# A change to a kernel

A Trainium2 kernel in raw Bass. Each change is traced through the code before it is run; then its result is given, and at the end why.

## The inputs

From the reference program:

~~~python
kernel_name = 'mk_decoder_postln_d1_seqx_r4_24ba00'
~~~

The reference program's inputs, by name, type and shape:

~~~text
x: float32 [8, 256, 256]
ctx_1024: float32 [8, 256, 256]
L0_attn_W_kv: float32 [256, 64]
L0_attn_g_kv: float32 [64]
L0_attn_W_kdec: float32 [64, 256]
L0_attn_W_vdec: float32 [64, 256]
L0_attn_W_q: float32 [256, 128]
L0_attn_W_qdec: float32 [128, 256]
L0_attn_W_krope: float32 [256, 512]
L0_attn_W_qrope: float32 [128, 512]
L0_attn_W_o: float32 [256, 256]
L0_xattn_W: float32 [256, 256]
L0_xattn_b: float32 [256]
L0_ffn_Wg: float32 [256, 8]
L0_ffn_bg: float32 [8]
L0_ffn_W1: float32 [8, 256, 1024]
L0_ffn_b1: float32 [8, 1024]
L0_ffn_W2: float32 [8, 1024, 256]
L0_ffn_b2: float32 [8, 256]
~~~

## The kernel

This version passes the check below. Parts that the changes do not touch are left out, as marked.

~~~python
import concourse.bass as bass
from concourse import mybir
from collections import Counter
from contextlib import ExitStack
F32 = mybir.dt.float32
F16 = mybir.dt.float16
BF16 = mybir.dt.bfloat16
I32 = mybir.dt.int32
ACT = mybir.ActivationFunctionType
ALU = mybir.AluOpType
AX = mybir.AxisListType
P = 128
B, T, D = 8, 256, 256
TT = T // P
DC = D // P
H = 16
HD = D // H
RD = 32
QK = 64
KVR, QR = 64, 128
E, F = 8, 1024
EW = 2 * D * F // P
PIECE = F
PIECES = EW // PIECE
EARLY = 4
FC = F // P
NT = B * TT
TOK = B * T
N_TILES = (2 * TOK + E * (P - 1)) // P
ROWS = TOK + P
W_SCALE = 64.0
RMS_EPS, LN_EPS = 1e-6, 1e-5
SELF_SCALE = float(HD + RD) ** -0.5
CROSS_SCALE = float(HD) ** -0.5
C_COS = 0
C_SIN = C_COS + T
C_ID = C_SIN + T
C_REV = C_ID + P
C_CNT = C_REV + E
C_LT = C_CNT + NT
C_TILE = C_LT + E * E
C_LANE = C_TILE + N_TILES
C_TOK1 = C_LANE + P
C_DUMMY = C_TOK1 + NT
C_EP = C_DUMMY + 1
C_E16 = C_EP + E
C_RP = C_E16 + E
C_ALL = C_RP + 1
M_QUERY = 0
M_KEY = M_QUERY + P
M_HALF = M_KEY + P
M_UP = M_HALF + 2 * P
M_ALL = M_UP + P
UNITS = {
# ... lines 55 to 67 left out
TENSOR_ORDER = """
# ... lines 69 to 95 left out
SCALAR_ORDER = """
# ... lines 97 to 117 left out
VECTOR_ORDER = """
# ... lines 119 to 137 left out
GPSIMD_ORDER = """
# ... lines 139 to 147 left out
SYNC_ORDER = """
# ... lines 149 to 159 left out
SCORE_PAIRS = """
# ... lines 161 to 164 left out
SWAPS = 4
LAST = [(0, 2), (2, 6), (6, 10), (10, 14), (14, 16)]
SEEN, FIRST = 5, 11
GATE = [(0, 0, SEEN * TT), (1, SEEN * TT, NT)]
LATE = [(5, 0), (5, 1), (5, 2), (5, 3), (6, 0), (6, 1), (4, 0), (4, 1), (4, 2), (4, 3), (7, 3), (6, 2), (6, 3), (7, 0), (7, 1), (7, 2)]
def pairs_in_turn():
    uses = [x for x in order(TENSOR_ORDER) if x[0] in ("self_max", "cross_max", "stack", "self_exp", "cross_exp")]
    return {use: int(bit) for use, bit in zip(uses, SCORE_PAIRS.replace("\n", ""))}
def order(text):
    for token in text.split():
        name, batch = token.split(".")
        unit, k = (name, 0) if name in UNITS else (name[:-1], int(name[-1]))
        yield UNITS[unit], k, int(batch)
def decoder_layer(nc, x, ctx_in, w_kv, g_kv, w_q, wq_content, wq_rope, wk_content, wk_rope, wv, wo, wx,
                  x_by_feature, xb, wg, bg, w_exp, b1t, b2, table, masks, out, x2_rows, acc_rows):
    stack = ExitStack()
    with stack:
        def sb(name, shape, dt=F32):
            return stack.enter_context(nc.sbuf_tensor(name, shape, dt))
        def sem(name):
            return stack.enter_context(nc.semaphore(name))
        tab = sb("tab", [P, C_ALL])
        ident = tab[:, C_ID:C_ID + P]
# ... lines 188 to 194 left out
        W_KV, W_Q, W_QR = 0, DC * KVR, DC * (KVR + QR)
        W_KR = W_QR + H * RD
        W_QC = W_KR + DC * H * RD
        W_KC = W_QC + H * HD
        W_V = W_KC + H * HD
        W_ALL = W_V + D
# ... lines 201 to 209 left out
        EW2, W2_AT = 2 * EW, 2 * DC * F
        w_sb = sb("w_sb", [P, E * EW2], F16)
        tail = w_sb[:, EARLY * EW2:E * EW2].bitcast(F32)
        def piece_parts(e, j):
            if j < DC:
                return [w_sb[:, bass.ds(e * EW2 + (a * DC * F + j * F), F)] for a in range(2)]
            at = e * EW2 + (W2_AT + (j - DC) * 2 * PIECE)
            both = w_sb[:, bass.ds(at, 2 * PIECE)].rearrange("p (f a d) -> p f a d", a=2, d=D)
            return [both[:, :, a, :] for a in range(2)]
        def staged(stage, j):
            return stage if j < DC else stage.rearrange("p (f d) -> p f d", d=D)
# ... lines 221 to 280 left out
        slot_w = sb("slot_w", [P, N_TILES])
        slot_t = [sb(f"slot_t{i}", [P, N_TILES]) for i in range(3)]
# ... lines 283 to 287 left out
        xg = [x_sb[:, i, :] for i in range(2)]
        xparts = xT[0][:, :].bitcast(F16).rearrange("p (u k c t) -> p u k c t", u=2, k=2, c=DC)
        xh = [xparts[:, i, 0, :, :] for i in range(2)]
        xl = [xparts[:, i, 1, :, :] for i in range(2)]
        act = probs[:, 0:4, :].rearrange("p a n -> p (a n)").rearrange("p (u f t) -> p u f t", u=2, f=FC)
        ah = wp[:, 0:2 * FC * P].rearrange("p (u f t) -> p u f t", u=2, f=FC)
        al = wp[:, 2 * FC * P:4 * FC * P].rearrange("p (u f t) -> p u f t", u=2, f=FC)
        yb = [x1[:, i, :] for i in range(2)]
        fin = w_sb[:, 0:NT * D * 2].bitcast(F32).rearrange("p (t d) -> p t d", d=D)
        fsmall = x2T[:, :, :].rearrange("p c t -> p (c t)")
        fst = fsmall[:, 0:NT * 6].rearrange("p (t s) -> p t s", s=6)
        fmv = fsmall[:, NT * 6:NT * 8].rearrange("p (t s) -> p t s", s=2)
        frs, fnb = fsmall[:, NT * 8:NT * 9], fsmall[:, NT * 9:NT * 10]
        W_RAW = [[(W_KV, W_QR, P)], [(W_QR, W_QC, P)], [(W_QC, W_KC, P), (W_KC, W_ALL, KVR)]]
        raw_xc, raw_cont = tail[:, 11264:11264 + W_QC], tail[:, 8192:8192 + W_ALL - W_QC]
        raw_masks = probs[:, :, :].rearrange("p a n -> p (a n)")[:, 0:M_ALL]
        ps_p = [stack.enter_context(nc.psum_tensor(f"scores{i}", [P, 2, 512], F32)) for i in range(2)]
        ps_x = [stack.enter_context(nc.psum_tensor(f"bank{i}", [P, 512], F32)) for i in range(4)]
        bank = [ps_p[i][:, j, :] for i in range(2) for j in range(2)] + [a[:, :] for a in ps_x]
        pair = pairs_in_turn()
        ps_kvT, ps_v = ps_x[1], ps_x[3]
        ps_ct = [ps_x[i] for i in (2, 3)]
        ps_rank = [ps_x[3], bank[1]]
        ps_slots = [ps_x[3][:, 0:2 * P], bank[1][:, T:T + 2 * P]]
        ps_fin = [ps_x[3], bank[1]]
        ps_kv, ps_q = ps_x[1], ps_x[1]
        ps_qk = [ps_x[i] for i in (2, 1)]
        ps_max = [ps_x[i] for i in (0, 2)]
        ps_o = [[ps_x[i] for i in (0, 2)], [ps_x[i] for i in (1, 0)]]
# ... lines 317 to 357 left out
        pe_xc, a_xc = sem("pe_stacks_transposed"), sem("stacks_ready")
        v_x2 = sem("x2_ready")
        x2_st = [sem(f"x2_stored{i}") for i in range(2)]
        pe_x2T, a_x2T = sem("pe_x2_transposed"), sem("x2T_ready")
        pe_lg, v_lg = sem("pe_logits"), sem("logits_ready")
        v_var0, p_rs0 = sem("kv_variance_ready"), sem("kv_root_ready")
        v_var = [sem(f"variance_ready{i}") for i in range(2)]
        p_rs = [sem(f"inverse_root_ready{i}") for i in range(2)]
        v_varf, p_rsf = sem("final_variance_ready"), sem("final_root_ready")
        v_ch = sem("vector_chain")
        b2_ld = sem("b2_loaded")
        v_rl, a_re, v_m, v_ms = sem("shifted_logits"), sem("gate_exp"), sem("choices_ready"), sem("choices_summed")
        pe_rank, v_key, v_oh, a_oh, pe_slot = sem("pe_ranks"), sem("slots_known"), sem("onehots_ready"), sem("slot_values_ready"), sem("pe_slots")
        v_S, v_sel, pe_fin = sem("slots_kept"), sem("tiles_selected"), sem("pe_slot_table")
        v_te, v_rows = sem("tile_experts_ready"), sem("slot_rows_ready")
        g_ld = [sem(f"slots_gathered{i}") for i in range(2)]
        pe_ft, a_xh, v_xl = sem("pe_slots_transposed"), sem("slots_high"), sem("slots_low")
        pe_h, a_g = sem("pe_hidden"), sem("hidden_act")
        v_ah, v_al = sem("hidden_high"), sem("hidden_low")
        pe_y, v_yt, v_y = sem("pe_expert_out"), sem("expert_biased"), sem("expert_weighted")
        sc_st = sem("scatter_added")
        f_ld = [sem(f"sums_loaded{i}") for i in range(len(LAST))]
        v_nb, v_f, a_f, f_st = sem("final_shift_ready"), sem("final_ready"), sem("final_ready_scalar"), sem("out_stored")
        def raw(at, n, rows=P):
            return raw_xc[0:rows, at:at + n] if at < W_QC else raw_cont[0:rows, at - W_QC:at - W_QC + n]
# ... lines 383 to 406 left out
        def piece(k, b):
            n = 4 * b + k
            stage = (wstage_early, wstage_late)[n >= EARLY * PIECES][k % 2]
            e, j = divmod(n, PIECES) if n < EARLY * PIECES else LATE[n - EARLY * PIECES]
            return n, stage, (n // 2 + 1) * 16, e, j
        block = stack.enter_context(nc.Block())
        @block.sync
        def _(sp):
            for u, k, b in order(SYNC_ORDER):
# ... lines 416 to 421 left out
                elif u == "load_constants":
                    for dst, src in const_loads[k]:
                        sp.dma_start(dst, src).then_inc((r_ld + [t_ld, c_ld])[k], 16)
                    if k == 4:
                        sp.wait_ge(c_ms, 1)
                        sp.dma_start(x2_rows[TOK:ROWS, :], oP[0][:, 0, :]).then_inc(z_st, 16)
                        sp.dma_start(acc_rows[TOK:ROWS, :], oP[0][:, 0, :]).then_inc(z_st, 16)
                elif u == "move_rope":
                    sp.wait_ge(p_qkl, b * 4 + k // 2 + 1)
# ... lines 431 to 456 left out
                        sp.wait_ge(w_lo[k % 2], n // 2)
                    if n >= EARLY * PIECES and k % 2:
                        sp.wait_ge(pe_qk, B * 4)
                        sp.wait_ge(pe_ct, B * 2)
                        sp.wait_ge(pe_v, B)
                    sp.dma_start(stage.unsqueeze(1), w_pieces[:, e * PIECES + j:e * PIECES + j + 1, :]).then_inc(w_ld[k % 2], 16)
            sp.wait_ge(pe_n1[0], B)
            sp.wait_ge(pe_n1[1], B)
            sp.dma_start(b2_sb, b2.rearrange("e d -> (e d)").partition_broadcast(P)).then_inc(b2_ld, 16)
            sp.wait_ge(sc_st, 16 * N_TILES)
            for k, (t0, t1) in enumerate(LAST):
                sp.dma_start(fin[:, t0:t1, :], acc_st_rows[:, t0:t1, :]).then_inc(f_ld[k], 16)
            for k, (t0, t1) in enumerate(LAST):
                sp.wait_ge(a_f, k + 1)
                if k == len(LAST) - 1:
                    sp.wait_ge(v_f, 1)
                sp.dma_start(out_rows[:, t0:t1, :], fin[:, t0:t1, :]).then_inc(f_st, 16)
            sp.wait_ge(f_st, 16 * len(LAST))
        @block.gpsimd
        def _(pool):
            nc.gpsimd.memset(minus_half[:, :], -0.5)
            nc.gpsimd.memset(oP[0][:, 0, :], 0.0)
            nc.gpsimd.memset(x1s[:, :, :, 3 * HD:], 0.0)
            nc.gpsimd.memset(cs[:, :, :, 3 * HD:], 0.0)
            nc.gpsimd.memset(v_sb[:, :, :, :], 1.0)
            nc.gpsimd.memset(c_sb[:, :, :, :], 1.0).then_inc(c_ms, 1)
            def gather(n):
                if n >= 2:
                    pool.wait_ge(pe_ft, n - 1)
                nc.gpsimd.indirect_dma_start(
                    out=xg[n % 2], out_offset=None, in_=x2_rows[0:SEEN * T, :] if n < FIRST else x2_rows[:, :],
                    in_offset=bass.IndirectOffsetOnAxis(ap=slot_row[:, n:n + 1], axis=0)).then_inc(g_ld[n % 2], 16)
            def inverse_root(value, have, n, done):
                pool.wait_ge(have, n)
                nc.gpsimd.tensor_tensor(value, value, minus_half[:, 0:value.shape[1]], ALU.pow).then_inc(done, 1)
            for u, k, b in order(GPSIMD_ORDER):
                if u == "split_low":
                    n, stage, _, e, j = piece(k, b)
                    pool.wait_ge(w_hi, n + 1)
                    hi, lo = piece_parts(e, j)
                    raw_piece = staged(stage, j)
                    nc.gpsimd.tensor_scalar(raw_piece, raw_piece, W_SCALE, None, ALU.mult).then_inc(p_ws, 1)
                    pool.wait_ge(p_ws, n // 2 + 1)
                    nc.gpsimd.tensor_tensor(lo, raw_piece, hi, ALU.subtract).then_inc(w_lo[k % 2], 1)
                elif u == "x_low":
                    pool.wait_ge(a_xT, b + 1)
                    nc.gpsimd.tensor_tensor(xTl[b % 2], x_sb[:, :, :], xTh[b % 2], ALU.subtract).then_inc(p_xT, 1)
                elif u == "latents_root":
                    inverse_root(rs[:, :], v_var0, b + 1, p_rs0)
                elif u == "rotate":
                    if b == 0 and k == 0:
                        pool.wait_ge(t_ld, 32)
                    pool.wait_ge(v_sw, b * 4 + k + 1)
                    nc.gpsimd.tensor_tensor(
                        swap[k][:, :, :], swap[k][:, :, :],
                        tab[:, C_SIN:C_SIN + T].unsqueeze(1).broadcast_to([P, 2, T]), ALU.mult).then_inc(p_sin, 1)
                elif u == "add":
                    pool.wait_ge(p_sin, b * 4 + k + 1)
                    nc.gpsimd.tensor_tensor(rope[:, k, :, :], rope[:, k, :, :], swap[k][:, :, :], ALU.add).then_inc(p_qk, 1)
                elif u == "low":
                    pool.wait_ge(a_qkh, b * 4 + k + 1)
                    nc.gpsimd.tensor_tensor(rope16[:, k, 1, :], rope[:, k, :, :].rearrange("p a t -> p (a t)"), rope16[:, k, 0, :],
                                            ALU.subtract).then_inc(p_qkl, 1)
                elif u == "self_root":
                    inverse_root(rstd[0][:, :], v_var[0], b + 1, p_rs[0])
                elif u == "cross_root":
                    inverse_root(rstd[1][:, :], v_var[1], b + 1, p_rs[1])
                elif u == "self_scale":
                    pool.wait_ge(v_x1, b + 1)
                    pool.wait_ge(a_x1h, b + 1)
                    nc.gpsimd.tensor_tensor(
                        x1s[:, :, :, HD:2 * HD].rearrange("p t h d -> p (t h) d"),
                        x1[:, :, :].rearrange("p t (h d) -> p (t h) d", d=HD),
                        x1s[:, :, :, 0:HD].rearrange("p t h d -> p (t h) d"), ALU.subtract).then_inc(p_x1l, 1)
                elif u == "context":
                    pool.wait_ge(a_ch, b + 1)
                    nc.gpsimd.tensor_tensor(
                        cs[:, :, :, 2 * HD:3 * HD].rearrange("p t h d -> p (t h) d"),
                        ctx_raw[:, :, :].rearrange("p t (h d) -> p (t h) d", d=HD),
                        cs[:, :, :, 0:HD].rearrange("p t h d -> p (t h) d"), ALU.subtract).then_inc(p_cl, 1)
                elif u == "gather_first":
                    pool.wait_ge(v_rows, 1)
                    pool.wait_ge(x2_st[0], 32 * SEEN)
                    pool.wait_ge(z_st, 32)
                    gather(0)
                    gather(1)
                elif u == "keep":
                    if b == 0:
                        pool.wait_ge(c_ld, 16 * len(const_loads[4]))
                    pool.wait_ge(v_x1, b + 1)
                    if b:
                        pool.wait_ge(v_r[1], b)
                    nc.gpsimd.tensor_tensor(x1_prev[:, :, :], x1[:, :, :], xb_sb[:, :].unsqueeze(1).broadcast_to([P, TT, D]),
                                            ALU.add).then_inc(p_prev, 1)
            def scatter(n):
                pool.wait_ge(v_y, n + 1)
                if n:
                    pool.wait_ge(sc_st, 16 * n)
                nc.gpsimd.indirect_dma_start(
                    out=acc_rows[:, :], out_offset=bass.IndirectOffsetOnAxis(ap=slot_row[:, n:n + 1], axis=0),
                    in_=yb[n % 2], in_offset=None, compute_op=ALU.add).then_inc(sc_st, 16)
            AHEAD = 4
            pool.wait_ge(x2_st[1], 32 * (B - SEEN))
            for n in range(2, AHEAD):
                gather(n)
            for n in range(N_TILES):
                if n + AHEAD - 1 == FIRST:
                    pool.wait_ge(v_rows, 2)
                if n and n + AHEAD - 1 < N_TILES:
                    gather(n + AHEAD - 1)
                scatter(n)
            pool.wait_ge(sc_st, 16 * N_TILES)
            for k, (t0, t1) in enumerate(LAST):
                inverse_root(frs[:, t0:t1], v_varf, k + 1, p_rsf)
        @block.scalar
        def _(act_e):
            act_e.wait_ge(c_ms, 1)
            def by_head(a):
                return a.rearrange("p t (h d) -> p (t h) d", d=HD)
            def part(a, n):
                return a[:, :, :, n * HD:(n + 1) * HD].rearrange("p t h d -> p (t h) d")
            def slots_high(n, u, source):
                act_e.wait_ge(pe_ft, n + 1)
                nc.scalar.activation(xh[u].rearrange("p c t -> p (c t)"), source[:, 0:D], ACT.Copy).then_inc(a_xh, 1)
            def gate_exp(g, t0, t1):
                act_e.wait_ge(v_rl, g + 1)
                nc.scalar.activation(exps[:, t0:t1, :], shift[:, t0:t1, :], ACT.Exp).then_inc(a_re, 1)
            def gate_values(t):
                act_e.wait_ge(v_oh, t + 1)
                nc.scalar.activation(oh_vals[:, t % 2, :, 0, :], oh_row[:, t % 2, :, :], ACT.Identity,
                                     scale=tab[:, C_TOK1 + t:C_TOK1 + t + 1])
                for c in range(2):
                    last = nc.scalar.activation(oh_vals[:, t % 2, c, 1, :], oh_row[:, t % 2, c, :], ACT.Identity,
                                                scale=rs1[:, 4 + c, t:t + 1])
                last.then_inc(a_oh, 1)
            done = Counter()
            for u, k, b in order(SCALAR_ORDER):
                if u == "projections_high":
                    act_e.wait_ge(r_ld[k], 16 * len(const_loads[k]))
                    for at, end, rows in W_RAW[k]:
                        last = nc.scalar.activation(wph[0:rows, at:end], raw(at, end - at, rows), ACT.Copy, scale=W_SCALE)
# ... lines 598 to 603 left out
                elif u == "content":
                    act_e.wait_ge(pe_ct, b * 2 + k + 1)
                    if b:
                        for i in range(4 * k, 4 * k + 4):
                            act_e.wait_ge(c_mv[i], b * 16)
                    nc.scalar.activation(cont16[:, k, 0, :], ps_ct[k][:, :], ACT.Copy, scale=1.0 / W_SCALE).then_inc(a_ct, 1)
                elif u == "kv_squares":
                    act_e.wait_ge(pe_qkv, b + 1)
# ... lines 612 to 616 left out
                elif u == "q_latents":
                    act_e.wait_ge(pe_qkv, b + 1)
                    if b:
                        act_e.wait_ge(pe_qk, b * 4)
                        act_e.wait_ge(pe_ct, b * 2)
                    nc.scalar.activation(qch[:, :], ps_q[:, 128:128 + T], ACT.Copy, scale=1.0 / W_SCALE).then_inc(a_qc, 1)
                elif u == "values":
                    act_e.wait_ge(pe_v, b + 1)
                    if b:
                        act_e.wait_ge(pe_pv[0], b * 4)
                    nc.scalar.activation(part(v_sb, 0), ps_v[:, :].rearrange("p (s d) -> p s d", d=HD), ACT.Copy,
                                         scale=1.0 / W_SCALE).then_inc(a_v, 1)
                elif u == "cast":
                    act_e.wait_ge(p_qk, b * 4 + k + 1)
# ... lines 631 to 674 left out
                elif u == "split_high":
# ... lines 676 to 694 left out
                    if n >= EARLY * PIECES + 15:
                        act_e.wait_ge(pe_pv[1], B * 4)
                    nc.scalar.activation(piece_parts(e, j)[0], staged(stage, j), ACT.Copy, scale=W_SCALE).then_inc(w_hi, 1)
                elif u in ("self_pv", "cross_pv"):
                    a = 0 if u == "self_pv" else 1
# ... lines 700 to 726 left out
            def hidden(n, u, e, half):
                act_e.wait_ge(pe_h, n * 2 + half + 1)
                for f in range(4 * half, 4 * half + 4):
                    last = nc.scalar.activation(
                        act[:, u, f, :], bank[2 + 2 * u + half][:, (f % 4) * P:(f % 4 + 1) * P], ACT.Gelu,
                        bias=b1_sb[:, bass.ds(e * FC + f, 1)], scale=1.0 / W_SCALE)
                last.then_inc(a_g, 1)
            def tile(n, u, split, following=True):
                e = act_e.value_load(tile_e[0:1, bass.ds(n, 1)], min_val=0, max_val=E - 1)
                if split is not None:
                    act_e.wait_ge(v_al, split)
                hidden(n, u, e, 0)
                if following:
                    slots_high(n + 1, 1 - u, bank[0])
                hidden(n, u, e, 1)
# ... lines 742 to 744 left out
                if n in (2, 3, 4):
                    gate_values(GATE[1][1] + 2 * (n - 2))
                    gate_values(GATE[1][1] + 2 * (n - 2) + 1)
            act_e.wait_ge(v_te, 2)
            with act_e.Fori(0, (N_TILES - 2 - FIRST) // 2) as j:
                for u in range(2):
                    tile(j * 2 + FIRST + u, (1 + u) % 2, j * 4 + 2 * u + 2 * (FIRST - 1))
            tile(N_TILES - 2, 1, 2 * (N_TILES - 3))
            tile(N_TILES - 1, 0, 2 * (N_TILES - 2), False)
            for k, (t0, t1) in enumerate(LAST):
                act_e.wait_ge(v_nb, k + 1)
                for t in range(t0, t1 - (k == len(LAST) - 1)):
                    last = nc.scalar.activation(fin[:, t, :], fin[:, t, :], ACT.Identity, bias=fnb[:, t:t + 1], scale=frs[:, t:t + 1])
                last.then_inc(a_f, 1)
        @block.vector
        def _(dve):
            chain = {"n": 0}
            def link(ins, plain=False):
                chain["n"] += 1
                ins.then_inc(v_ch, 1)
                dve.wait_ge(v_ch, chain["n"])
                if plain:
                    nc.vector.memset(spare[:, 0:1], 0.0)
# ... lines 768 to 771 left out
            def layer_norm(x, a):
                for t in range(TT):
                    last = nc.vector.bn_stats(stats[a][:, t, :], x[:, t, :])
                link(last, plain=True)
                for t in range(TT):
                    last = nc.vector.bn_aggr(mv[a][:, t, :], stats[a][:, t, :])
                link(last)
                nc.vector.tensor_scalar(rstd[a][:, :], mv[a][:, :, 1], LN_EPS, None, ALU.add).then_inc(v_var[a], 1)
            def layer_norm_scale(x, a, b, ready):
                dve.wait_ge(p_rs[a], b + 1)
                for t in range(TT):
                    last = nc.vector.tensor_scalar(x[:, t, :], x[:, t, :], mv[a][:, t, 0:1], rstd[a][:, t:t + 1],
                                                   ALU.subtract, ALU.mult)
                last.then_inc(ready, 1)
# ... lines 786 to 800 left out
            def max_transposed(a, b):
                dve.wait_ge(pe_mT[a], b + 1)
                if b:
                    dve.wait_ge(pe_t[a], b * (H // 2))
                nc.vector.tensor_copy(mT[a][:, :], ps_max[a][:, 0:T // 2].bitcast(BF16)).then_inc(v_mT[a], 1)
            def over_e(a):
                return a.unsqueeze(2).broadcast_to([P, a.shape[1], E])
            def low_slots(n, u, source):
                dve.wait_ge(a_xh, n + 1)
                nc.vector.tensor_tensor(xl[u].rearrange("p c t -> p (c t)"), source[:, 0:D],
                                        xh[u].rearrange("p c t -> p (c t)"), ALU.subtract).then_inc(v_xl, 1)
            def gate_shift(g, t0, t1):
                at = slice(t0, t1)
                link(nc.vector.tensor_reduce(rs1[:, 0, at], logits[:, at, :], axis=AX.X, op=ALU.max))
                nc.vector.tensor_tensor(shift[:, at, :], logits[:, at, :], over_e(rs1[:, 0, at]), ALU.subtract).then_inc(v_rl, 1)
            def gate_choose(g, t0, t1):
                at = slice(t0, t1)
                dve.wait_ge(a_re, g + 1)
# ... lines 819 to 837 left out
                link(nc.vector.tensor_tensor(rs1[:, 4:6, at], rs1[:, 2:4, at], rs1[:, 6:7, at].broadcast_to([P, 2, t1 - t0]), ALU.mult))
            def gate_slots(g, t0, t1):
                at, n = slice(t0, t1), t1 - t0
                dve.wait_ge(pe_rank, g + 1)
# ... lines 842 to 857 left out
            def gate_onehots(t):
                if t >= 2:
                    dve.wait_ge(pe_slot, 2 * (t - 1))
                lanes = tab[:, C_LANE:C_LANE + P].unsqueeze(1).broadcast_to([P, 2, P])
                for o, i in ((oh_lane, 2), (oh_row, 0)):
                    last = nc.vector.tensor_tensor(o[:, t % 2, :, :], lanes,
                                                   rs1[:, i:i + 2, t].unsqueeze(2).broadcast_to([P, 2, P]), ALU.is_equal)
                last.then_inc(v_oh, 1)
            def count_tiles(count, tiles, scratch):
                over = scratch[:, 0:E * NT].rearrange("p (e k) -> p e k", e=E)
                link(nc.vector.tensor_tensor(over, count[:, :].unsqueeze(2).broadcast_to([P, E, NT]),
                                             tab[:, C_CNT:C_CNT + NT].unsqueeze(1).broadcast_to([P, E, NT]), ALU.is_gt))
                link(nc.vector.tensor_reduce(tiles[:, :], over, axis=AX.X, op=ALU.add))
            def tiles_before(start, tiles, scratch):
                earlier = scratch[:, 0:E * E].rearrange("p (e k) -> p e k", e=E)
                link(nc.vector.tensor_tensor(earlier, tiles[:, :].unsqueeze(1).broadcast_to([P, E, E]),
                                             tab[:, C_LT:C_LT + E * E].rearrange("p (e k) -> p e k", e=E), ALU.mult))
                link(nc.vector.tensor_reduce(start[:, :], earlier, axis=AX.X, op=ALU.add))
            def tile_choice(i0, i1, start, tiles, scratch):
                n = i1 - i0
                nc.vector.tensor_scalar(slot_t[2][:, i0:i1], tab[:, C_TILE:C_TILE + n], own[:, 3:4], None, ALU.is_equal).then_inc(v_sel, 1)
                link(nc.vector.tensor_tensor(start[:, :], start[:, :], tiles[:, :], ALU.add))
                past = scratch[:, 0:n * E].rearrange("p (i e) -> p i e", e=E)
                link(nc.vector.tensor_tensor(past, tab[:, C_TILE:C_TILE + n].unsqueeze(2).broadcast_to([P, n, E]),
                                             start[:, :].unsqueeze(1).broadcast_to([P, n, E]), ALU.is_ge))
                link(nc.vector.tensor_reduce(slot_t[0][:, i0:i1], past, axis=AX.X, op=ALU.add))
                nc.vector.tensor_scalar(tile_e[:, i0:i1], slot_t[0][:, i0:i1], float(E - 1), None, ALU.min).then_inc(v_te, 1)
# ... lines 885 to 1059 left out
            def gate_late_rows():
                dve.wait_ge(pe_fin, 2)
                at, n = slice(FIRST, N_TILES), N_TILES - FIRST
                link(nc.vector.tensor_copy(slot_t[0][:, at], ps_fin[1][:, 0:n]))
                link(nc.vector.tensor_copy(slot_w[:, at], ps_fin[1][:, n:2 * n]))
                link(nc.vector.tensor_scalar(slot_t[1][:, at], slot_t[0][:, at], 0.0, tab[:, C_DUMMY:C_DUMMY + 1],
                                             ALU.is_equal, ALU.mult))
                link(nc.vector.tensor_tensor(slot_t[0][:, at], slot_t[0][:, at], slot_t[1][:, at], ALU.add))
                nc.vector.tensor_scalar(slot_row[:, at], slot_t[0][:, at], -1.0, None, ALU.add).then_inc(v_rows, 1)
            def split_hidden(n, u, half):
                dve.wait_ge(a_g, n * 2 + half + 1)
                at = slice(4 * half, 4 * half + 4)
                nc.vector.tensor_copy(ah[:, u, at, :], act[:, u, at, :]).then_inc(v_ah, 1)
                dve.wait_ge(v_ah, n * 2 + half + 1)
                nc.vector.tensor_tensor(al[:, u, at, :], act[:, u, at, :], ah[:, u, at, :], ALU.subtract).then_inc(v_al, 1)
            def weigh(n, u, after):
                e = dve.value_load(tile_e[0:1, bass.ds(n, 1)], min_val=0, max_val=E - 1)
                dve.wait_ge(pe_y, n + 1)
                if after is not None:
                    dve.wait_ge(sc_st, after)
                nc.vector.scalar_tensor_tensor(yb[u], bank[6 + u][:, 0:D], 1.0 / W_SCALE,
                                               b2_sb[:, bass.ds(e * D, D)], ALU.mult, ALU.add).then_inc(v_yt, 1)
                dve.wait_ge(v_yt, n * 2 + 1)
                nc.vector.scalar_tensor_tensor(yb[u], bank[6 + u][:, D:2 * D], 1.0 / W_SCALE, yb[u],
                                               ALU.mult, ALU.add).then_inc(v_yt, 1)
                dve.wait_ge(v_yt, n * 2 + 2)
                nc.vector.tensor_scalar(yb[u], yb[u], slot_w[:, bass.ds(n, 1)], None, ALU.mult).then_inc(v_y, 1)
            def tile(n, u, following=True):
                split_hidden(n, u, 0)
                if following:
                    low_slots(n + 1, 1 - u, bank[0])
                split_hidden(n, u, 1)
            dve.wait_ge(v_lg, B)
            gate_shift(*GATE[1])
            dve.wait_ge(v_te, 1)
            dve.wait_ge(v_rows, 1)
# ... lines 1096 to 1098 left out
            for n in range(FIRST):
# ... lines 1100 to 1109 left out
                elif n == 5:
                    dve.wait_ge(pe_slot, 2 * NT)
                    nc.vector.tensor_tensor(slots_all, ps_slots[1], slots_kept, ALU.add).then_inc(v_S, 1)
                elif n == 6:
# ... lines 1114 to 1116 left out
            with dve.Fori(0, (N_TILES - 2 - FIRST) // 2) as j:
                for u in range(2):
                    tile(j * 2 + FIRST + u, (1 + u) % 2)
                    weigh(j * 2 + FIRST - 1 + u, u % 2, (j * 2 + FIRST - 2 + u) * 16)
            tile(N_TILES - 2, 1)
            weigh(N_TILES - 3, 0, (N_TILES - 4) * 16)
            split_hidden(N_TILES - 1, 0, 0)
            weigh(N_TILES - 2, 1, (N_TILES - 3) * 16)
            split_hidden(N_TILES - 1, 0, 1)
            weigh(N_TILES - 1, 0, (N_TILES - 2) * 16)
            def last_shift(k):
                dve.wait_ge(p_rsf, k + 1)
                at = slice(*LAST[k])
                link(nc.vector.tensor_tensor(fnb[:, at], fmv[:, at, 0], frs[:, at], ALU.mult))
                nc.vector.tensor_scalar(fnb[:, at], fnb[:, at], -1.0, None, ALU.mult).then_inc(v_nb, 1)
            for k, (t0, t1) in enumerate(LAST):
                dve.wait_ge(f_ld[k], 16)
                for t in range(t0, t1):
                    last = nc.vector.bn_stats(fst[:, t, :], fin[:, t, :])
                link(last)
                for t in range(t0, t1):
                    last = nc.vector.bn_aggr(fmv[:, t, :], fst[:, t, :])
                link(last)
                nc.vector.tensor_scalar(frs[:, t0:t1], fmv[:, t0:t1, 1], LN_EPS, None, ALU.add).then_inc(v_varf, 1)
                if k:
                    last_shift(k - 1)
            last_shift(len(LAST) - 1)
            t = NT - 1
            nc.vector.tensor_scalar(fin[:, t, :], fin[:, t, :], fmv[:, t, 0:1], frs[:, t:t + 1], ALU.subtract, ALU.mult).then_inc(v_f, 1)
        @block.tensor
        def _(pe):
            mm = nc.tensor.matmul
            def three(o, lhs, rhs, first=True, final=True):
                mm(o, lhs[0], rhs[0], start=first, stop=False, skip_group_check=True)
                mm(o, lhs[0], rhs[1], start=False, stop=False, skip_group_check=True)
                return mm(o, lhs[1], rhs[0], start=False, stop=final, skip_group_check=True)
            def w_part(at, n, rows=P):
                return wph[0:rows, at:at + n], wpl[0:rows, at:at + n]
            def transpose_max(a, b):
                pe.wait_ge(v_nm[a], b + 1)
                out_b = ps_max[a][:, 0:T // 2].bitcast(BF16)
                for t in range(TT):
                    last = nc.tensor.transpose(out_b[:, t * P:(t + 1) * P], negm[a][:, t, :], ident_b[:, :])
                last.then_inc(pe_mT[a], 1)
            def weighted_values(g, values, causal):
                for k in range(TT):
                    for j in range(4):
                        h = 4 * g + j
                        o = ps_o[0 if causal else 1][g % 2][32 * j:32 * j + 32, :]
                        if k == 0 or not causal:
                            last = mm(o[:, 0:T], values[:, k, h, :], probs[:, g % 2 * 4 + j, k * T:(k + 1) * T],
                                      start=(k == 0), stop=(k == 1), skip_group_check=True)
                        else:
                            last = mm(o[:, P:T], values[:, k, h, :], probs[:, g % 2 * 4 + j, T:T + P],
                                      start=False, stop=True, skip_group_check=True)
                last.then_inc(pe_pv[0 if causal else 1], 1)
            def by_token(a):
                for t in range(TT):
                    for g in range(4):
                        last = nc.tensor.transpose(ps_tok[a][t][:, g * P:(g + 1) * P], oP[a][:, g, t * P:(t + 1) * P], ident)
                last.then_inc(pe_n1[a], 1)
            def back(a):
                for c in range(DC):
                    for t in range(TT):
                        last = nc.tensor.transpose(ps_back[a][:, c * T + t * P:c * T + (t + 1) * P],
                                                   o_tok[:, t, c * P:(c + 1) * P], ident)
                last.then_inc(pe_n2[a], 1)
            def project_heads(a, w):
                for t in range(TT):
                    for c in range(DC):
                        last = mm(ps_out[a][:, t * D:(t + 1) * D], oT[:, c, t * P:(t + 1) * P], w[:, c, :],
                                  start=(c == 0), stop=(c == DC - 1))
                last.then_inc(pe_w[a], 1)
            def self_max_part(h, part, b):
                hp, rows, s = h // 2, slice(QK * (h % 2), QK * (h % 2) + QK), ps_p[pair["self_max", h // 2, b]][:, h % 2, :]
                q, key = qk16[rows, hp, 0, 0:T], qk16[rows, hp, 0, T:2 * T]
                if part == 0:
                    return mm(s[:, 0:P], q[:, 0:P], key[:, 0:P], start=True, stop=False, skip_group_check=True)
                if part == 3:
                    return mm(s[:, P:3 * P], q[:, P:T], key[:, 0:T], start=False, stop=False, skip_group_check=True)
                at, half = (0, 2 * P)[part // 3], part % 3 - 1
                return mm(s[:, at + half * QK:at + P], half_b[rows, half, :], mask_b[rows, 0:P - half * QK],
                          start=False, stop=half == 1, skip_group_check=True)
# ... lines 1200 to 1215 left out
            def cross_exp_part(h, part, b):
                hp, r, t = h // 2, QK * (h % 2), part // 2
                rows, s = slice(r, r + QK), ps_p[pair["cross_exp", h // 2, b]][:, h % 2, t * T:(t + 1) * T]
                if part % 2 == 0:
                    return mm(s, xc[rows, hp, 1, t * P:(t + 1) * P], xc[rows, hp, 0, :], start=True, stop=False)
                return mm(s, ident_b[rows, r + hp:r + hp + 1].broadcast_to([QK, P]), mT[1][rows, :], start=False, stop=True)
            def cross_max_part(h, t, b):
                hp, rows = h // 2, slice(QK * (h % 2), QK * (h % 2) + QK)
                return mm(ps_p[pair["cross_max", h // 2, b]][:, h % 2, t * T:(t + 1) * T], xc[rows, hp, 0, t * P:(t + 1) * P], xc[rows, hp, 1, :],
                          start=True, stop=True)
            def gate_ranks(g, t0, t1):
                pe.wait_ge(v_m, g + 1)
                pe.wait_ge(v_ms, 1)
# ... lines 1229 to 1243 left out
            def gate_scatter(g, t, first, last=None):
                pe.wait_ge(a_oh, t + 1)
                for c in range(2):
                    mm(ps_slots[g], oh_lane[:, t % 2, c, :], oh_vals[:, t % 2, c, :, :].rearrange("p a l -> p (a l)"),
                       start=(t == first and c == 0), stop=(t == (last or first + 1) and c == 1)).then_inc(pe_slot, 1)
            def gate_table(g, slots, i0, i1):
                pe.wait_ge(v_S, SEEN + g)
                pe.wait_ge(v_sel, g + 1)
                for i in range(2):
                    last = mm(ps_fin[g][:, i * (i1 - i0):(i + 1) * (i1 - i0)], slots_of(slots, i), slot_t[2][:, i0:i1], start=True, stop=True)
                last.then_inc(pe_fin, 1)
            def slots_of(slots, i):
                return slots[:, i * P:(i + 1) * P]
            at, covered = Counter(), {}
            def once(semaphore, value):
                if value > covered.get(id(semaphore), 0):
                    covered[id(semaphore)] = value
                    pe.wait_ge(semaphore, value)
            held = [None, None]
            def slots_in(n, u, loaded, target):
                pe.wait_ge(g_ld[u], loaded)
                for c in range(DC):
                    last = nc.tensor.transpose(target[:, c * P:(c + 1) * P], xg[u][:, c * P:(c + 1) * P], ident)
                last.then_inc(pe_ft, 1)
            def pair_free(i):
                if held[i]:
                    once(*held[i])
            def bank0_free():
                once(v_n1[1], at["cross_norm"])
                once(v_r[1], at["cross_out"])
                once(a_o[1], at["cross_pv1"])
                once(a_n2[0], at["self_back"])
                once(v_mT[0], at["self_negate"])
                once(v_n1[0], at["self_norm"])
                once(v_r[0], at["self_out"])
                once(a_o[0], at["self_pv0"])
            def bank1_free():
                once(a_n2[1], at["cross_back"])
                once(v_n1[1], at["cross_norm"])
                once(a_o[1], at["cross_pv0"])
                once(v_xl, at["first_slots"])
                once(v_kvT, at["kv_transpose"])
                once(v_qc, at["latents"])
                once(v_sw, at["rope1"])
            def bank2_free():
                once(v_ct, at["content0"])
                once(v_mT[1], at["cross_negate"])
                once(v_sw, at["rope0"])
                once(v_n1[0], at["self_norm"])
                once(a_o[0], at["self_pv1"])
                once(a_x2T, at["x2_transpose"])
            def bank3_free():
                once(v_ct, at["content1"])
                once(v_rows, at["gate_first_table"])
                once(v_key, at["gate_ranks"])
                once(v_S, at["gate_scatter"])
                once(v_lg, at["logits"])
                once(a_v, at["values"])
# ... lines 1302 to 1505 left out
            def weights(e, at, n):
                return w_bytes[:, bass.ds(e + 2 * at, 2 * n)].bitcast(F16)
            def up(u, f, e):
                o = bank[2 + 2 * u + f // 4][:, (f % 4) * P:(f % 4 + 1) * P]
                for c in range(DC):
                    hi = weights(e, c * F + f * P, P)
                    lo = weights(e, DC * F + c * F + f * P, P)
                    mm(o, hi, xh[u][:, c, :], start=(c == 0), stop=False)
                    mm(o, hi, xl[u][:, c, :], start=False, stop=False)
                    last = mm(o, lo, xh[u][:, c, :], start=False, stop=(c == DC - 1))
                if f % 4 == 3:
                    last.then_inc(pe_h, 1)
            def down(u, f, e):
                at = W2_AT + f * 2 * D
                o = bank[6 + u]
                mm(o[:, 0:2 * D], ah[:, u, f, :], weights(e, at, 2 * D), start=(f == 0), stop=(f == FC - 1),
                   skip_group_check=True)
                last = mm(o[:, 0:D], al[:, u, f, :], weights(e, at, D), start=False, stop=(f == FC - 1),
                          skip_group_check=True)
                if f == FC - 1:
                    last.then_inc(pe_y, 1)
            LAG = 4
            expert = [pe.alloc_register(f"expert_{name}") for name in ("before", "now", "next")]
            def load_expert(k, n):
                pe.reg_load(expert[k], tile_e[0:1, bass.ds(n, 1)])
            def shift_experts():
                pe.reg_mov(expert[0], expert[1])
                pe.reg_mov(expert[1], expert[2])
            def weights_at(k):
                return nc.tensor.snap(nc.tensor.snap(expert[k], min_val=0, max_val=E - 1) * (2 * EW2))
            def tile(n, u, act_read, loaded, out_read, first=False):
                before, now = None if first else weights_at(0), weights_at(1)
                pe.wait_ge(v_xl, n + 1)
                if act_read is not None:
                    pe.wait_ge(a_g, act_read)
                for f in range(FC + LAG):
                    if f < FC:
                        up(u, f, now)
                    if f == FC // 2 and loaded is not None:
                        slots_in(n + 1, 1 - u, loaded, bank[0])
                    if f == LAG and not first:
                        pe.wait_ge(v_al, n * 2 - 1)
                        if out_read is not None:
                            pe.wait_ge(v_y, out_read)
                    if f == LAG + FC // 2 and not first:
                        pe.wait_ge(v_al, n * 2)
                    if f >= LAG and not first:
                        down(1 - u, f - LAG, before)
                    if f == FC + 1 and loaded is not None:
                        load_expert(2, n + 1)
                shift_experts()
# ... lines 1557 to 1574 left out
            N = N_TILES
            tile(N - 2, 1, 2 * (N - 3), 16 * ((N + 1) // 2), N - 4)
            tile(N - 1, 0, 2 * (N - 2), None, N - 3)
            last_at = weights_at(0)
            pe.wait_ge(v_y, N - 2)
            for half in range(2):
                pe.wait_ge(v_al, 2 * N - 1 + half)
                for f in range(4 * half, 4 * half + 4):
                    down(0, f, last_at)
def _table():
    import numpy as np
    t = np.zeros((P, C_ALL), np.float32)
    lane = np.arange(P)
    inv = 1.0 / 10000.0 ** (np.arange(0, RD, 2, dtype=np.float32) / RD)
    freqs = np.outer(np.arange(T, dtype=np.float32), inv).astype(np.float32)
    r = lane % RD
    i = r % (RD // 2)
    sign = np.where(r < RD // 2, -1.0, 1.0)
    t[:, C_COS:C_COS + T] = np.cos(freqs).T[i] / W_SCALE
    t[:, C_SIN:C_SIN + T] = np.sin(freqs).T[i] * sign[:, None] / W_SCALE
    t[:, C_ID:C_ID + P] = np.eye(P)
    t[:, C_REV:C_REV + E] = E - np.arange(E)
    t[:, C_CNT:C_CNT + NT] = P * np.arange(NT)
    t[:, C_LT:C_LT + E * E] = (np.arange(E)[None, :] < np.arange(E)[:, None]).reshape(-1)
    t[:, C_TILE:C_TILE + N_TILES] = np.arange(N_TILES)
    t[:, C_LANE:C_LANE + P] = lane
    t[:, C_TOK1:C_TOK1 + NT] = P * np.arange(NT)[None, :] + lane[:, None] + 1
    t[:, C_DUMMY] = TOK + 1 + lane
    t[:, C_EP:C_EP + E] = np.arange(E)[None, :] == lane[:, None] // NT
    t[:, C_E16:C_E16 + E] = NT * np.arange(E)
    t[:, C_RP] = lane % NT
    return t
def _masks():
    import numpy as np
    t = np.zeros((P, M_ALL), np.float32)
    lane = np.arange(P)
    row = lane % QK
    t[:, M_QUERY:M_QUERY + P] = np.where(lane[None, :] > row[:, None], -1e30, 0.0)
    t[:, M_KEY:M_KEY + P] = np.where(row[:, None] + QK > lane[None, :], -1e30, 0.0)
    for a in range(2):
        t[:, M_HALF + a * P:M_HALF + (a + 1) * P] = lane[None, :] == row[:, None] + a * QK
    t[:, M_UP:M_UP + P] = lane[:, None] < lane[None, :]
    return t
def kernel(**inputs):
# ... lines 1619 to 1634 left out
    aps = [nc.dram_tensor(k, v.shape, F32, kind="ExternalInput").ap() for k, v in arrays.items()]
    out = nc.dram_tensor("out", (B, T, D), F32, kind="ExternalOutput").ap()
    x2_rows = nc.dram_tensor("x2_rows", (ROWS, D), F32, kind="Internal").ap()
    acc_rows = nc.dram_tensor("acc_rows", (ROWS, D), F32, kind="Internal").ap()
# ... lines 1639 to 1641 left out
~~~

## The check

Each version is built for the chip and then run in the instruction-level simulator with its race detector on. The run must end, and the outputs must be finite and agree with the reference within bounds. A version can fail by a data race, a semaphore race, a deadlock, NaN or inf, wrong values, a read of memory that it has not written, or a refusal by the build. The simulator fills memory that was never written with NaN and refuses most reads of bytes that still belong to an earlier tile.

## Change 1, to the kernel above

~~~diff
--- before.py
+++ after.py
@@ -294,6 +294,9 @@
         al = wp[:, 2 * FC * P:4 * FC * P].rearrange("p (u f t) -> p u f t", u=2, f=FC)
         yb = [x1[:, i, :] for i in range(2)]
         fin = w_sb[:, 0:NT * D * 2].bitcast(F32).rearrange("p (t d) -> p t d", d=D)
+        own_lane = w_sb[:, EW2:EW2 + 2 * NT].bitcast(F32)
+        onehot_last = w_sb[:, EW2 + 2 * NT:EW2 + 2 * NT + TOK].rearrange("p (t l) -> p t l", l=P)
+        y_high, y_low = [w_sb[:, EW2 + 2 * NT + TOK + i * D:EW2 + 2 * NT + TOK + (i + 1) * D] for i in range(2)]
         fsmall = x2T[:, :, :].rearrange("p c t -> p (c t)")
         fst = fsmall[:, 0:NT * 6].rearrange("p (t s) -> p t s", s=6)
         fmv = fsmall[:, NT * 6:NT * 8].rearrange("p (t s) -> p t s", s=2)
@@ -304,6 +307,7 @@
         ps_p = [stack.enter_context(nc.psum_tensor(f"scores{i}", [P, 2, 512], F32)) for i in range(2)]
         ps_x = [stack.enter_context(nc.psum_tensor(f"bank{i}", [P, 512], F32)) for i in range(4)]
         bank = [ps_p[i][:, j, :] for i in range(2) for j in range(2)] + [a[:, :] for a in ps_x]
+        sums = [bank[i][:, a * D:(a + 1) * D] for i in (0, 1, 4, 5, 2, 3, 7, 6) for a in range(2)]
         pair = pairs_in_turn()
         ps_kvT, ps_v = ps_x[1], ps_x[3]
         ps_ct = [ps_x[i] for i in (2, 3)]
@@ -364,6 +368,7 @@
         v_var = [sem(f"variance_ready{i}") for i in range(2)]
         p_rs = [sem(f"inverse_root_ready{i}") for i in range(2)]
         v_varf, p_rsf = sem("final_variance_ready"), sem("final_root_ready")
+        p_own, p_last, v_last, pe_sum = sem("last_lanes_known"), sem("last_onehots_ready"), sem("last_output_split"), sem("pe_sums")
         v_ch = sem("vector_chain")
         b2_ld = sem("b2_loaded")
         v_rl, a_re, v_m, v_ms = sem("shifted_logits"), sem("gate_exp"), sem("choices_ready"), sem("choices_summed")
@@ -463,12 +468,13 @@
             sp.wait_ge(pe_n1[0], B)
             sp.wait_ge(pe_n1[1], B)
             sp.dma_start(b2_sb, b2.rearrange("e d -> (e d)").partition_broadcast(P)).then_inc(b2_ld, 16)
-            sp.wait_ge(sc_st, 16 * N_TILES)
+            sp.wait_ge(sc_st, 16 * (N_TILES - 1))
             for k, (t0, t1) in enumerate(LAST):
                 sp.dma_start(fin[:, t0:t1, :], acc_st_rows[:, t0:t1, :]).then_inc(f_ld[k], 16)
             for k, (t0, t1) in enumerate(LAST):
-                sp.wait_ge(a_f, k + 1)
-                if k == len(LAST) - 1:
+                if k < len(LAST) - 1:
+                    sp.wait_ge(a_f, k + 1)
+                else:
                     sp.wait_ge(v_f, 1)
                 sp.dma_start(out_rows[:, t0:t1, :], fin[:, t0:t1, :]).then_inc(f_st, 16)
             sp.wait_ge(f_st, 16 * len(LAST))
@@ -559,13 +565,20 @@
             pool.wait_ge(x2_st[1], 32 * (B - SEEN))
             for n in range(2, AHEAD):
                 gather(n)
-            for n in range(N_TILES):
+            for n in range(N_TILES - 1):
                 if n + AHEAD - 1 == FIRST:
                     pool.wait_ge(v_rows, 2)
                 if n and n + AHEAD - 1 < N_TILES:
                     gather(n + AHEAD - 1)
                 scatter(n)
-            pool.wait_ge(sc_st, 16 * N_TILES)
+                if n == N_TILES - 4:
+                    nc.gpsimd.tensor_scalar(own_lane, tab[:, C_CNT:C_CNT + NT], -1.0, slot_t[0][:, N_TILES - 1:N_TILES],
+                                            ALU.mult, ALU.add).then_inc(p_own, 1)
+                    pool.wait_ge(p_own, 1)
+                    for t in range(NT):
+                        last = nc.gpsimd.tensor_scalar(onehot_last[:, t, :], tab[:, C_LANE:C_LANE + P], 1.0, own_lane[:, t:t + 1],
+                                                       ALU.add, ALU.is_equal)
+                    last.then_inc(p_last, 1)
             for k, (t0, t1) in enumerate(LAST):
                 inverse_root(frs[:, t0:t1], v_varf, k + 1, p_rsf)
         @block.scalar
@@ -751,10 +764,10 @@
                     tile(j * 2 + FIRST + u, (1 + u) % 2, j * 4 + 2 * u + 2 * (FIRST - 1))
             tile(N_TILES - 2, 1, 2 * (N_TILES - 3))
             tile(N_TILES - 1, 0, 2 * (N_TILES - 2), False)
-            for k, (t0, t1) in enumerate(LAST):
+            for k, (t0, t1) in enumerate(LAST[:-1]):
                 act_e.wait_ge(v_nb, k + 1)
-                for t in range(t0, t1 - (k == len(LAST) - 1)):
-                    last = nc.scalar.activation(fin[:, t, :], fin[:, t, :], ACT.Identity, bias=fnb[:, t:t + 1], scale=frs[:, t:t + 1])
+                for t in range(t0, t1):
+                    last = nc.scalar.activation(fin[:, t, :], sums[t], ACT.Identity, bias=fnb[:, t:t + 1], scale=frs[:, t:t + 1])
                 last.then_inc(a_f, 1)
         @block.vector
         def _(dve):
@@ -1072,7 +1085,7 @@
                 nc.vector.tensor_copy(ah[:, u, at, :], act[:, u, at, :]).then_inc(v_ah, 1)
                 dve.wait_ge(v_ah, n * 2 + half + 1)
                 nc.vector.tensor_tensor(al[:, u, at, :], act[:, u, at, :], ah[:, u, at, :], ALU.subtract).then_inc(v_al, 1)
-            def weigh(n, u, after):
+            def weigh(n, u, after, final=False):
                 e = dve.value_load(tile_e[0:1, bass.ds(n, 1)], min_val=0, max_val=E - 1)
                 dve.wait_ge(pe_y, n + 1)
                 if after is not None:
@@ -1083,7 +1096,12 @@
                 nc.vector.scalar_tensor_tensor(yb[u], bank[6 + u][:, D:2 * D], 1.0 / W_SCALE, yb[u],
                                                ALU.mult, ALU.add).then_inc(v_yt, 1)
                 dve.wait_ge(v_yt, n * 2 + 2)
-                nc.vector.tensor_scalar(yb[u], yb[u], slot_w[:, bass.ds(n, 1)], None, ALU.mult).then_inc(v_y, 1)
+                if final:
+                    nc.vector.tensor_scalar(y_high, yb[u], slot_w[:, n:n + 1], None, ALU.mult).then_inc(v_last, 1)
+                    dve.wait_ge(v_last, 1)
+                    nc.vector.scalar_tensor_tensor(y_low, yb[u], slot_w[:, n:n + 1], y_high, ALU.mult, ALU.subtract).then_inc(v_last, 1)
+                else:
+                    nc.vector.tensor_scalar(yb[u], yb[u], slot_w[:, bass.ds(n, 1)], None, ALU.mult).then_inc(v_y, 1)
             def tile(n, u, following=True):
                 split_hidden(n, u, 0)
                 if following:
@@ -1123,16 +1141,15 @@
             split_hidden(N_TILES - 1, 0, 0)
             weigh(N_TILES - 2, 1, (N_TILES - 3) * 16)
             split_hidden(N_TILES - 1, 0, 1)
-            weigh(N_TILES - 1, 0, (N_TILES - 2) * 16)
+            weigh(N_TILES - 1, 0, (N_TILES - 2) * 16, True)
             def last_shift(k):
                 dve.wait_ge(p_rsf, k + 1)
                 at = slice(*LAST[k])
-                link(nc.vector.tensor_tensor(fnb[:, at], fmv[:, at, 0], frs[:, at], ALU.mult))
-                nc.vector.tensor_scalar(fnb[:, at], fnb[:, at], -1.0, None, ALU.mult).then_inc(v_nb, 1)
+                nc.vector.scalar_tensor_tensor(fnb[:, at], fmv[:, at, 0], -1.0, frs[:, at], ALU.mult, ALU.mult).then_inc(v_nb, 1)
             for k, (t0, t1) in enumerate(LAST):
-                dve.wait_ge(f_ld[k], 16)
+                dve.wait_ge(pe_sum, k + 1)
                 for t in range(t0, t1):
-                    last = nc.vector.bn_stats(fst[:, t, :], fin[:, t, :])
+                    last = nc.vector.bn_stats(fst[:, t, :], sums[t])
                 link(last)
                 for t in range(t0, t1):
                     last = nc.vector.bn_aggr(fmv[:, t, :], fst[:, t, :])
@@ -1140,9 +1157,10 @@
                 nc.vector.tensor_scalar(frs[:, t0:t1], fmv[:, t0:t1, 1], LN_EPS, None, ALU.add).then_inc(v_varf, 1)
                 if k:
                     last_shift(k - 1)
-            last_shift(len(LAST) - 1)
-            t = NT - 1
-            nc.vector.tensor_scalar(fin[:, t, :], fin[:, t, :], fmv[:, t, 0:1], frs[:, t:t + 1], ALU.subtract, ALU.mult).then_inc(v_f, 1)
+            dve.wait_ge(p_rsf, len(LAST))
+            for t in range(*LAST[-1]):
+                last = nc.vector.tensor_scalar(fin[:, t, :], sums[t], fmv[:, t, 0:1], frs[:, t:t + 1], ALU.subtract, ALU.mult)
+            last.then_inc(v_f, 1)
         @block.tensor
         def _(pe):
             mm = nc.tensor.matmul
@@ -1581,6 +1599,17 @@
                 pe.wait_ge(v_al, 2 * N - 1 + half)
                 for f in range(4 * half, 4 * half + 4):
                     down(0, f, last_at)
+            pe.wait_ge(v_y, N - 1)
+            pe.wait_ge(p_last, 1)
+            for i, y in enumerate((y_high, y_low)):
+                pe.wait_ge(v_last, i + 1)
+                for t in range(NT):
+                    mm(sums[t], onehot_last[:, t, :], y, start=(i == 0 and t % 2 == 0), stop=False, skip_group_check=True)
+            for k, (t0, t1) in enumerate(LAST):
+                pe.wait_ge(f_ld[k], 16)
+                for t in range(t0, t1):
+                    last = mm(sums[t], ident, fin[:, t, :], start=False, stop=True, skip_group_check=True)
+                last.then_inc(pe_sum, 1)
 def _table():
     import numpy as np
     t = np.zeros((P, C_ALL), np.float32)
~~~

### Trace

1. The diff, in order.
   - New views of `w_sb`: `own_lane` (f32, 32 f16 columns from `EW2`), `onehot_last` (2048 columns), `y_high` and `y_low` (256 each). `sums` gives sixteen half-bank views of all eight PSUM banks.
   - Semaphores `p_own, p_last, v_last, pe_sum` are added.
   - Sync loads `fin` after 16*(N_TILES-1), and the last store waits only on `v_f`.
   - Pool scatters one tile less, drops its closing `sc_st` wait, and builds one-hots at n == N_TILES-4.
   - Scalar handles `LAST[:-1]`, reading `sums`.
   - Vector: `weigh(..., True)` writes `y_high` and `y_low`; `last_shift` becomes one op; statistics read `sums`; the last group is normalised on Vector.
   - Tensor adds one-hot matmuls and identity matmuls into `sums`.

2. Constants. N_TILES = (4096 + 1016)//128 = 39, so the last tile is n = 38 with u = 0. EW = 4096 and EW2 = 8192. `fin` takes f16 columns 0..8191, exactly expert 0. The new views take 8192..10783, inside expert 1 (to 16383) and below `tail` at 32768. The byte offset 16384 suits f32. No SBUF allocation is added.

3. May Pool overwrite expert 1 at n = 35? `scatter(35)` waits `v_y` 36, hence `pe_y` 36, so tiles 0..35 have finished with their weights. Tiles are sorted by expert within each `tile_choice` call (`start <= tile` counted, capped at 7). An expert 1 tile at 36 or later would need nearly all choices on experts 0 and 1; with ordinary routing experts 2..7 hold about 24 tiles and tiles 36..38 are expert 6 or 7. Expert 0, under `fin`, ends earlier still. The first writers of the region (scalar high, Vector low) precede PE's reads. This safety rests on the drawn data, not on a wait.

4. Does `slot_t[0][:, 38]` hold the row number plus one when Pool reads it? `tile_choice` also writes `slot_t[0]`, as a count of experts. `gate_late_rows` waits `pe_fin` 2, which needs `v_sel` 2 from the late choice, then copies in the table and adds the dummy, each through `link`. Only then does it write `slot_row` with `v_rows`. Pool waited `v_rows` 2 at n = 8. The value is therefore token+1, or 2049+lane for a dummy.

5. One-hot by hand. `own_lane[:, t]` = -128t + token+1, and the test is l+1 == own_lane, so l = token-128t. Token 300 gives t = 2, l = 44, matching `C_TOK1`. A dummy at t = 15 gives 129+lane, above the largest l+1 of 128, so no column matches. `p_own` orders `own_lane` before its readers. The Trainium skill (GPSIMD Engine Reference) warns that consecutive Pool instructions are no barrier between cores; here each core reads its own partitions, a semaphore is waited anyway, and the last op's completion covers all cores after their earlier shares. One immediate with one [P,1] pointer is an ordinary scalar form.

6. Is `fin[p, t]` row 128t+p? The definition of `acc_st_rows` is left out. Tokens at [p, t] have row 128t+p by `C_TOK1`, and the rows initialised for the scatter must use that order. The printed lines are consistent, though that view is unseen.

7. Pool loop. `gather(n+3)` runs for n = 1..35, so the last is 38. Scatters 0..37 need `v_y` up to 38; the plain `weigh` calls supply exactly 38. Sync waits 608 = 16*38, reached by serialised scatters. `weigh(38)` waits `sc_st` 592, so scatter 36, the last user of `yb[0]`, is done. The removed Pool wait guarded nothing that `inverse_root` touches; sync keeps its own wait.

8. Final weighing. `v_yt` 78 orders `yb[0]`; `y_high` increments `v_last` to 1, then Vector waits and writes `y_low`, yb*w - y_high. The pair carries nearly full precision. Each has one tensor input more at most and all lie in SBUF from partition 0. The f16 areas were last read by PE before `pe_y` 39.

9. Are all eight banks free before PE writes `sums`?
   - Bank 0: `v_xl` 39, waited in tile 38, implies `a_xh` 39.
   - Bank 1: the last table reads precede `v_rows` 2, reached through `p_last`.
   - Banks 4, 5 (tile 37): `v_al` 76 implies `a_g` 76.
   - Banks 2, 3 (tile 38): `v_al` 78 implies `a_g` 78.
   - Bank 7: `v_y` 38 is waited.
   - Bank 6: both its reads precede `v_last` 1, waited before the first matmul.

10. Written bits. For i = 0, t even starts and clears the bank; t odd has start False, finds clear bits and overwrites the other half. PSUM — Partial Sum Buffer in the Trainium skill gives this as the valid idiom for disjoint columns. For i = 1 and the identity pass, bits are set and values add. The f32 identity times f32 `fin` is a 128x128 by 128x256 product into half a bank. `fin` is fully loaded, guarded by `f_ld[k]`.

11. Could readers meet PE in a bank? `LAST` boundaries 0,2,6,10,14,16 are even, so groups own whole banks: {0}, {1,4}, {5,2}, {3,7}, {6}. All one-hot passes end before group 0's identity pass, and `pe_sum` rises on the group's last matmul, in order. Vector reads group k after `pe_sum` k+1. Scalar reads it only after `v_nb` k+1, issued after Vector's statistics were linked and it moved to another group's banks. Group 4 is read by Vector alone.

12. Tail counts. `last_shift` 0..3 gives `v_nb` 4, and scalar waits 1..4. Its op gives -mean*rstd. `v_varf` and `p_rsf` reach 5; Vector waits 5 before using `frs`. Scalar overwrites `fin` after PE read it, through `pe_sum` and `v_nb`. Sync stores groups 0..3 on `a_f` 1..4 and group 4 on `v_f` 1, raised by the second op. Statistics and scaling read one PSUM input, which VectorE permits.

13. Could the chain stall? PE's `p_last` needs only scatter 35's predecessors; `v_last` needs `pe_y` 39, already issued. Pool then waits `v_varf`, which needs `pe_sum`, then `f_ld`, then scatter 37, issued earlier on Pool. No cycle appears. Four more semaphores fit unless the unseen list is nearly full.

14. Forecast. No fault is found. The riskiest access is Pool's and Vector's reuse of expert 1's weights, together with the earlier `fin` load, while tile 38 runs; `pool.wait_ge(v_y, n + 1)` in `scatter` closes it with tiles expert-sorted within each `tile_choice` call. Residual doubt lies in that data dependence, how the detector treats register-addressed weight reads, and the unseen `acc_st_rows`. A pass is expected.

Verdict before the run: it passes the check (chance of passing: 82 in 100).

### Result

The version passed the check. It also gave the right result on a Trainium2 chip.

## Why change 1 passed

A near version failed with a data race:

~~~text
PsumBankConflict: PSUM bank conflict (core 0): Activation READ(bank2) and the earlier DVE READ(bank2) both use PSUM bank 6, partitions 0-31, and nothing orders them: the earlier instruction is DVE instruction #1069 and engine Activation is only synchronized with DVE instructions through #1068.
[cut]
~~~

From that version to this one:

~~~diff
--- before.py
+++ after.py
@@ -473,6 +473,7 @@
                 sp.dma_start(fin[:, t0:t1, :], acc_st_rows[:, t0:t1, :]).then_inc(f_ld[k], 16)
             for k, (t0, t1) in enumerate(LAST):
-                sp.wait_ge(a_f, k + 1)
-                if k == len(LAST) - 1:
+                if k < len(LAST) - 1:
+                    sp.wait_ge(a_f, k + 1)
+                else:
                     sp.wait_ge(v_f, 1)
                 sp.dma_start(out_rows[:, t0:t1, :], fin[:, t0:t1, :]).then_inc(f_st, 16)
@@ -764,7 +765,7 @@
             tile(N_TILES - 2, 1, 2 * (N_TILES - 3))
             tile(N_TILES - 1, 0, 2 * (N_TILES - 2), False)
-            for k, (t0, t1) in enumerate(LAST):
+            for k, (t0, t1) in enumerate(LAST[:-1]):
                 act_e.wait_ge(v_nb, k + 1)
-                for t in range(t0, t1 - (k == len(LAST) - 1)):
+                for t in range(t0, t1):
                     last = nc.scalar.activation(fin[:, t, :], sums[t], ACT.Identity, bias=fnb[:, t:t + 1], scale=frs[:, t:t + 1])
                 last.then_inc(a_f, 1)
@@ -1157,7 +1158,8 @@
                 if k:
                     last_shift(k - 1)
-            last_shift(len(LAST) - 1)
-            t = NT - 1
-            nc.vector.tensor_scalar(fin[:, t, :], sums[t], fmv[:, t, 0:1], frs[:, t:t + 1], ALU.subtract, ALU.mult).then_inc(v_f, 1)
+            dve.wait_ge(p_rsf, len(LAST))
+            for t in range(*LAST[-1]):
+                last = nc.vector.tensor_scalar(fin[:, t, :], sums[t], fmv[:, t, 0:1], frs[:, t:t + 1], ALU.subtract, ALU.mult)
+            last.then_inc(v_f, 1)
         @block.tensor
         def _(pe):
~~~

The riskiest place is the end of `LAST`. `sums` gives each PSUM bank two 256-column halves, so `sums[14]` and `sums[15]` are both in bank 6, the tensor `bank2`. The PSUM page of the Trainium skill says that ScalarE and VectorE reading one bank and quadrant at once collide, even on disjoint columns.

The near version let Scalar normalise t = 14 while Vector normalised t = 15. Its message names an Activation read and DVE instruction #1069, both on bank 6, with Activation synchronised only through #1068. The DVE read is likely the closing `tensor_scalar` on `sums[t]`, and #1068 likely the last `v_nb` increment. Nothing ordered the two reads.

Here `for k, (t0, t1) in enumerate(LAST[:-1]):` keeps Scalar out of bank 6, and `for t in range(*LAST[-1]):` gives both halves to Vector. Sync's last store accordingly waits on `v_f` alone.

Groups 0 to 3 own banks {0}, {1,4}, {5,2}, {3,7}. Vector raises `v_nb` for group k only after its linked statistics on k and on k + 1, so Scalar reads banks that Vector has left. PE raises `pe_sum` on a group's last matmul and then writes only other banks.

In the kernel before change 1 these two engines read SBUF `fin` here, where the PSUM bank rule does not apply.

The trace in hindsight. The forecast was right. Step 11 decided it: even `LAST` boundaries give each group whole banks, and "Group 4 is read by Vector alone".

Step 3 is false in "would need nearly all choices on experts 0 and 1" and "This safety rests on the drawn data, not on a wait". Experts 0 and 1 together fill at most (4096 + 254)//128 = 33 tiles under any routing: if all 11 tiles before `FIRST` are theirs, at most 22 follow from index 11, up to index 32; if fewer are, at most (254 + 1536 + 254)//128 = 15 follow, up to index 25. Tiles 36 to 38 cannot use expert 1, so the wait for `v_y` 36 suffices. Step 14 repeats the error where it says "Residual doubt lies in that data dependence".

Step 6 rested on the left-out `acc_st_rows`. The passing check settles that view for the tested inputs, and also the detector's treatment of register-addressed weight reads. The chip run gave the right result.

To carry over. When a tail moves from SBUF tiles to half-bank PSUM slices, list which engines read each bank, and give both halves to one engine or order the two engines by a semaphore, even when both only read.
